# A change to a kernel

A Trainium2 kernel in raw Bass. Each change is traced through the code before it is run; then its result is given, and at the end why.

## The inputs

The reference program's inputs, by name, type and shape:

~~~text
x: float32 [3125, 256]
src: int32 [100000]
dst: int32 [100000]
edge_weight: float32 [100000]
L0_gnn_W: float32 [2, 256, 256]
L0_gnn_attn_l: float32 [2, 256]
L0_gnn_attn_r: float32 [2, 256]
L0_gnn_bias: float32 [2, 256]
L0_ffn_Wg: float32 [256, 8]
L0_ffn_bg: float32 [8]
L0_ffn_W1: float32 [8, 256, 512]
L0_ffn_b1: float32 [8, 512]
L0_ffn_W2: float32 [8, 512, 256]
L0_ffn_b2: float32 [8, 256]
L1_ffn_W_gat: float32 [256, 16]
L1_ffn_att_src: float32 [4, 4]
L1_ffn_att_dst: float32 [4, 4]
L1_ffn_b_gat: float32 [16]
L1_ffn_ln_gamma: float32 [16]
L1_ffn_ln_beta: float32 [16]
L1_ffn_W1: float32 [4, 256, 512]
L1_ffn_b1: float32 [4, 512]
L1_ffn_W2: float32 [4, 512, 256]
L1_ffn_b2: float32 [4, 256]
L1_ffn_edge_index: int32 [2, 65536]
L2_gnn_W_nb: float32 [256, 256]
L2_gnn_b_nb: float32 [256]
L2_gnn_W_self: float32 [256, 256]
L2_gnn_b_self: float32 [256]
L2_ffn_router_w1: float32 [256, 128]
L2_ffn_router_b1: float32 [128]
L2_ffn_router_w2: float32 [128, 6]
L2_ffn_router_b2: float32 [6]
L2_ffn_expert_w1: float32 [6, 256, 256]
L2_ffn_expert_b1: float32 [6, 256]
L2_ffn_expert_w2: float32 [6, 256, 256]
L2_ffn_expert_b2: float32 [6, 256]
L2_ffn_expert_w3: float32 [6, 256, 256]
L2_ffn_expert_b3: float32 [6, 256]
L3_gnn_W: float32 [256, 8, 32]
L3_gnn_att_src: float32 [8, 32]
L3_gnn_att_dst: float32 [8, 32]
L3_gnn_bias: float32 [256]
L3_ffn_router_w: float32 [8, 256]
L3_ffn_w1: float32 [8, 256, 256]
L3_ffn_b1: float32 [8, 256]
L3_ffn_w2: float32 [8, 256, 256]
L3_ffn_b2: float32 [8, 256]
~~~

## The kernel

This version passes the check below. Parts that the changes do not touch are left out, as marked.

~~~python
from contextlib import ExitStack, contextmanager
import concourse.bass as bass
from concourse import mybir
ALU = mybir.AluOpType
ACT = mybir.ActivationFunctionType
F32 = mybir.dt.float32
I32 = mybir.dt.int32
BF16 = mybir.dt.bfloat16
U32 = mybir.dt.uint32
AX = mybir.AxisListType.X
P = 128
D = 256
KT = D // P
LN_EPS = 1e-5
SLOPE = 0.2
U = 5
SLOTS = 8
DIGITS = 4
RING = 4
# ... lines 20 to 36 left out
    def sb(self, name, shape, dt=F32):
        return self.stack.enter_context(self.nc.sbuf_tensor(f"{self.name}_{name}", shape, dt))
    def sem(self, name):
        s = self.nc.alloc_semaphore(f"{self.name}_{name}")
        self.sems.append(s)
        return s
# ... lines 43 to 49 left out
class Ahead:
    def __init__(self, nc, stack, name, w_in, b_in, w_out, b_out):
        self.E, self.HT = w_in.shape[0], w_in.shape[2] // P
        E, HT = self.E, self.HT
        sb = lambda n, shape: stack.enter_context(nc.sbuf_tensor(f"{name}_{n}", shape, F32))
        self.w1, self.w2 = sb("w1", [P, E, KT, HT * P]), sb("w2", [P, E, HT, D])
        self.b1, self.b2 = sb("b1", [P, E, HT]), sb("b2", [P, E, D])
        self.landed, self.count = nc.alloc_semaphore(f"{name}_landed"), 3 + E
# ... lines 58 to 67 left out
        self.eng, self.sem, self.n = eng, sem, 0
# ... lines 69 to 72 left out
    def add(self, ins):
        self.n += 1
        ins.then_inc(self.sem, 1)
# ... lines 76 to 80 left out
def when(eng, c, sem, value):
    eng.wait_ge(sem, value)
    eng.sem_inc(c.passed, 1)
class Graph:
# ... lines 85 to 88 left out
        self.whole = edges // F
# ... lines 90 to 101 left out
    def allot(self, st, NT):
        sb = lambda n, shape, dt=F32: st.sb(f"{self.tag}_{n}", shape, dt)
        sem = lambda n: st.sem(f"{self.tag}_{n}")
# ... lines 105 to 108 left out
        self.info, self.mine = sb("info", [P, NT, 4], I32), sb("mine", [P, NT, 4], I32)
# ... lines 110 to 121 left out
        self.chain, self.loaded, self.cleared = sem("chain"), sem("loaded"), sem("cleared")
# ... lines 123 to 126 left out
        self.asked, self.got, self.filled, self.emptied = (sem(n) for n in ("asked", "got", "filled", "emptied"))
        self.stored, self.stored_too, self.sized, self.padded = (sem(n) for n in ("stored", "stored_too", "sized", "padded"))
def build_graphs(nc, c, m, g, weight, weights_main, wide_row, setting, x):
    NT = c.NT
# ... lines 131 to 138 left out
    with stage(nc, "graphs") as st:
        sb, sem = st.sb, st.sem
        side = WeightRows(st, c, setting, 0)
# ... lines 142 to 191 left out
        with nc.Block() as block:
# ... lines 193 to 222 left out
            def _(sp):
                def rows_of(s, tile, ap):
                    for lo, hi in s.parts:
                        sp.dma_start(tile[lo:hi, :], ap[lo * s.F:hi * s.F].rearrange("(p f) -> p f", f=s.F)).then_inc(s.loaded, 16)
                    if s.rest:
                        sp.dma_start(tile[s.whole:s.whole + 1, 0:s.rest],
                                     ap[s.whole * s.F:s.edges].rearrange("(a f) -> a f", a=1)).then_inc(s.loaded, 16)
# ... lines 230 to 233 left out
                sp.dma_start(before_i[1:1 + behind, :], m.dst[0:behind * F].rearrange("(p f) -> p f", f=F)[:, F - 1:F],
                             allow_slow_non_contiguous=True).then_inc(m.loaded, 16)
# ... lines 236 to 263 left out
                def lists(s, targets):
                    wide = lambda tile: bass.AP(tile[:, :].tensor, tile[:, :].offset, [tile[:, :].ap[0], [SLOTS, s.F // SLOTS], [1, ENTRY]])
                    for tile, target in zip(s.line, targets):
                        sp.dma_start(target.rearrange("(p q) e -> p q e", q=s.F // SLOTS), wide(tile)).then_inc(s.listed, 16)
# ... lines 268 to 298 left out
            def _(dve):
# ... lines 300 to 505 left out
                def sizes_of(s, done):
                    ch, mine, row, units, row_i, scan = s.ch, s.mine, s.row, s.units, s.row_i, s.scan
# ... lines 508 to 599 left out
                dve.wait_ge(m.loaded, 16 * (3 * m.loads + 1))
# ... lines 601 to 606 left out
                dve.wait_ge(g.loaded, 16 * 2 * g.loads)
# ... lines 608 to 680 left out
            def _(pool):
# ... lines 682 to 693 left out
                def order(s):
# ... lines 695 to 700 left out
                    pool.dma_start(s.mine[:, :, :], s.ranked.rearrange("(t p) w -> p t w", p=P)).then_inc(s.mine_in, 16)
                def fetch(s, ways):
                    final_entry = pool.to_reg(s.last_entry)
                    pool.wait_ge(s.listed, 16 * len(s.line))
                    pool.wait_ge(s.sized, 1)
                    n = pool.value_load(s.chunk_i[0:1, 0:1], min_val=1, max_val=s.chunks)
                    with pool.Fori(0, n) as k:
                        when(pool, c, s.asked, k + 1)
                        for t in range(NT):
                            pool.indirect_dma_start(
                                out=s.raw[:, t, :], out_offset=None, in_=s.entries[:, :],
                                in_offset=bass.IndirectOffsetOnAxis(ap=s.at_i[:, t:t + 1].bitcast(U32), axis=0),
                                bounds_check=final_entry, oob_is_err=False).then_inc(s.got, 16)
                        if ways == 3:
                            when(pool, c, s.filled, k + 1)
                            with pool.Fori(0, NT // 3) as h:
                                write_tile(pool, s, h * 3 + 2, s.stored_too)
# ... lines 718 to 739 left out
def prepare(nc, c, name, src, weights, width, norm=True, bias=None, attend=None, transposed=False,
            hidden=None, rows=None, own=None, xn_rows=False, scores=None, neighbours=None, keep_xt=False, add=False, ready=None, lead=False, place=None, kept_rows=None, keep_xn=False, row_bias=None, rectify=False, plus=None, xn_to=None, ahead=None):
    NB = c.NT // U
    H = attend[0] if attend else 0
    N = width + 2 * H
# ... lines 745 to 750 left out
    with stage(nc, name) as st:
        sb, sem = st.sb, st.sem
# ... lines 753 to 755 left out
        xt = sb("xt", [P, 2, U, D]) if not keep_xt else None
        out_rows = sb("rows", [P, c.NT, row_width]) if rows is not None and kept_rows is None else None
# ... lines 758 to 768 left out
        chain_sem, loaded, weighed, flipped_w = (sem(n) for n in ("chain", "loaded", "weighed", "flipped_w"))
        varied, rooted, normed, flipped, turned = (sem(n) for n in ("varied", "rooted", "normed", "flipped", "turned"))
        multiplied, taken, evacuated = (sem(n) for n in ("multiplied", "taken", "evacuated"))
# ... lines 772 to 808 left out
        with nc.Block() as block:
            @block.sync
            def _(sp):
                with nc.allow_non_contiguous_dma(reason="small weights, loaded once"):
                    for tile, source in loads:
                        sp.dma_start(tile, source).then_inc(loaded, 16)
                    if ahead is not None:
                        ahead.load(sp)
                if own is not None and place is None:
# ... lines 818 to 822 left out
                    sp.wait_ge(stored, 16 * NB)
                if xn_to is not None:
                    for i in range(NB):
                        sp.wait_ge(normed, i + 1)
                        sp.dma_start(xn_to[i * (U * P):(i + 1) * (U * P), :].rearrange("(j p) d -> p j d", p=P),
                                     c.xt[:, i * (U * D):(i + 1) * (U * D)].rearrange("p (j d) -> p j d", d=D)).then_inc(stored, 16)
                    sp.wait_ge(stored, 16 * NB)
            @block.vector
            def _(dve):
# ... lines 832 to 853 left out
                def weigh():
                    if loads:
                        dve.wait_ge(loaded, 16 * len(loads))
# ... lines 857 to 872 left out
                def take(i):
                    for j in range(U):
# ... lines 875 to 887 left out
                        dve.sem_inc(taken, 1)
# ... lines 889 to 907 left out
            def _(pe):
# ... lines 909 to 918 left out
                def free(i, j):
                    if i:
                        if vector_reads:
                            pe.wait_ge(taken, (i - 1) * U + j + 1)
# ... lines 923 to 944 left out
                if transposed:
                    pe.wait_ge(loaded, 16 * len(loads))
# ... lines 947 to 994 left out
            def _(pool):
# ... lines 996 to 1011 left out
                pool.wait_ge(spread, (16 if place is None else 32) * c.NT)
def count_neighbours(nc, c, name, table, base_row, counts):
    PAIRS, HI, SUBS = (c.NT + 1) // 2, c.NT, 8
# ... lines 1015 to 1021 left out
    with stage(nc, name) as st:
        sb, sem = st.sb, st.sem
# ... lines 1024 to 1036 left out
        idx_in, taken, listed, flipped, copied = (sem(n) for n in ("idx_in", "taken", "listed", "flipped", "copied"))
# ... lines 1038 to 1046 left out
        def fetch(eng, tile, landed, i, k, units):
            for par in range(2):
                b = eng.value_load(base_row[0:1, bass.ds(i * 2 + par, 1)], min_val=0, max_val=blocks - 2 * UNITS)
                at = (b + k * UNITS) % units
                eng.dma_start(tile[:, par, :].rearrange("p (u s) -> p u s", s=SLOTS),
                              table[bass.ds(at * (P * SLOTS), P * WIDE), 0].rearrange("(u p s) -> p u s", p=P, s=SLOTS)).then_inc(landed, 16)
# ... lines 1053 to 1063 left out
        with nc.Block() as block:
# ... lines 1065 to 1088 left out
            def _(pool):
                units = pool.value_load(base_row[0:1, c.NT:c.NT + 1], min_val=1, max_val=blocks - 2 * UNITS)
                fetch(pool, idx, idx_in, 0, 0, units)
                with pool.Fori(0, PAIRS - 1) as i:
                    when(pool, c, taken, i + 1)
                    fetch(pool, idx, idx_in, i + 1, 0, units)
                trips_n, trips_h = trip_counts(pool), piece_trips(pool)
                with pool.Fori(0, trips_n) as e:
# ... lines 1097 to 1099 left out
                    fetch(pool, idx_x, idx_x_in, i, k, units)
# ... lines 1101 to 1130 left out
            def _(pe):
# ... lines 1132 to 1139 left out
                def products(a, done):
                    for j in range(J):
                        for par in range(2):
                            rows = slice(par * WIDE, (par + 1) * WIDE)
# ... lines 1144 to 1171 left out
            def _(dve):
# ... lines 1173 to 1180 left out
                ch(dve.tensor_tensor(size[:, 0:c.NT], base_f[:, 1:c.NT + 1], base_f[:, 0:c.NT], ALU.subtract))
# ... lines 1182 to 1190 left out
                def split(tile, limit_of, landed, through, free, done):
# ... lines 1192 to 1198 left out
                    if free is not None:
# ... lines 1200 to 1203 left out
                def split_pair(i):
                    split(idx, limits[:, bass.ds(i, 1), 0:2].rearrange("p o k -> p (o k)"), idx_in, i * 32 + 32, taken, listed)
# ... lines 1206 to 1240 left out
                ch(dve.tensor_scalar(limits[:, :, :], limits[:, :, :], float(WIDE), None, ALU.subtract))
                ch(dve.tensor_copy(limit[:, :], limits[:, 0, :]))
                trips_n, trips_s, trips_h = trip_counts(dve), sub_trips(dve), piece_trips(dve)
                with dve.Fori(0, trips_n) as e:
# ... lines 1245 to 1250 left out
                    ch(dve.tensor_scalar(limit[:, :], limit[:, :], float(WIDE), more[:, 0:1], ALU.subtract, ALU.mult))
# ... lines 1252 to 1271 left out
def attend_dense(nc, c, name, counts, rows, own_rows, out, clear):
    RW = D + 2
    HI, G, Q = c.NT, 2, 5
    QH, W = HI // Q, G * P
    NG = (c.NT + G - 1) // G
    LAST, COLS = c.NT - (NG - 1) * G, NG * G
    whole = c.N // P
    SPAN, KEPT = 60.0, 1.0 - SLOPE
    BY_VECTOR = (1, 3)
# ... lines 1281 to 1287 stand in the diff
        far, own_far, inside, own_inside, under = (sb(n, [P, COLS]) for n in ("far", "own_far", "inside", "own_inside", "under"))
        ends, ends_t, ends_d, spans = sb("ends", [P, 2]), sb("ends_t", [2, 1]), sb("ends_d", [2, 2]), sb("spans", [P, 3])
        gap, bands_i = sb("gap", [1, 1]), sb("bands_i", [1, 1], I32)
        upper, lower, top = (sb(n, [P, 1]) for n in ("upper", "lower", "top"))
        er, z, m, self_w, self_low = (sb(n, [P, COLS]) for n in ("er", "z", "m", "self_w", "self_low"))
        factors = sb("factors", [P, 6, COLS])
        den, ref = sb("den", [P, COLS]), sb("ref", [P, COLS])
        has, now, rden = (sb(n, [P, G]) for n in ("has", "now", "rden"))
        fade, mix = sb("fade", [P, 2, G]), sb("mix", [P, 2, G])
# ... lines 1297 to 1303 stand in the diff
        lowered, scaled, factored, faded, finished = (sem(n) for n in ("lowered", "scaled", "factored", "faded", "finished"))
        ps = c.psum
        A, C, B, DD, SA, SC = range(6)
        own = own_rows[:, :].rearrange("p (t w) -> p t w", w=RW)
# ... lines 1308 to 1317 left out
        def bands_of(eng):
            eng.wait_ge(known, 1)
            return eng.value_load(bands_i[0:1, 0:1], min_val=1, max_val=1 << 16)
        with nc.Block() as block:
# ... lines 1322 to 1327 stand in the diff
                    sp.sem_inc(counts_in[q], 16)
                bands = bands_of(sp)
                with sp.Fori(0, bands) as b:
                    with sp.Fori(0, NG) as g:
# ... lines 1332 to 1341 left out
            def _(act):
# ... lines 1343 to 1345 left out
                def diagonals(b, g):
                    n = b * NG + g
                    when(act, c, spread, n + 1)
                    for k in range(G):
                        act.activation(diag[:, k, :], c.ident[:, :], ACT.Copy, scale=factors[:, B, bass.ds(g * G + k, 1)])
                    for k in range(G):
                        ins = act.activation(diag[:, G + k, :], c.ident[:, :], ACT.Copy, scale=factors[:, DD, bass.ds(g * G + k, 1)])
                    ins.then_inc(diagonal, 1)
# ... lines 1354 to 1380 left out
                def group(b, g, first=False, last=False):
# ... lines 1382 to 1384 left out
                    if not last:
                        diagonals(b, g + 1)
# ... lines 1387 to 1391 left out
                    if not first:
                        older(b, g - 1, G)
                with act.Fori(0, bands) as b:
                    for k in range(2):
# ... lines 1396 to 1403 stand in the diff
                        group(b, g)
                    group(b, NG - 1, last=True)
                    fades(b, NG - 1)
                    older(b, NG - 1, LAST)
            @block.tensor
            def _(pe):
# ... lines 1410 to 1412 left out
                pe.wait_ge(ended, 1)
                pe.transpose(ps[0:2, 7, 0:P], ends[:, :], c.ident[:, :]).then_inc(ended_t, 1)
                pe.wait_ge(ended_d, 1)
                pe.matmul(ps[:, 7, P:P + 2], c.ones[0:2, :], ends_d[:, :], start=True, stop=True).then_inc(ended_t, 1)
# ... lines 1417 to 1422 left out
                def products(b, g, q, size):
# ... lines 1424 to 1427 left out
                    for k in range(size):
                        for h in range(QH):
                            at = q * QH + h
                            ins = pe.matmul(sums_of(n, k, D + 1), w[:, at, k * P:(k + 1) * P], all_rows[:, at, 1:RW], start=(at == 0), stop=False)
                    ins.then_inc(multiplied, 1)
                def own_products(b, g, size):
                    n = b * NG + g
                    when(pe, c, selves, n + 1)
                    for k in range(size):
                        ins = pe.matmul(sums_of(n, k, D + 1), self_d[:, k, :], own_rows[:, bass.ds((g * G + k) * RW + 1, D + 1)], start=False, stop=True)
                    ins.then_inc(summed, 1)
                def group(b, g, last=False):
# ... lines 1440 to 1443 left out
                        spreads(b, g + 1)
                    products(b, g, 2, size)
                    products(b, g, 3, size)
                    products(b, g, 4, size)
# ... lines 1448 to 1453 stand in the diff
            @block.vector
# ... lines 1455 to 1461 stand in the diff
                dve.sem_inc(finished, 2)
                ch.add(dve.tensor_reduce(ends[:, 0:1], own[:, :, 0], AX, ALU.max))
                ch(dve.tensor_scalar(own_far[:, 0:HI], own[:, :, 0], -1.0, None, ALU.mult))
                ch(dve.tensor_reduce(ends[:, 1:2], own_far[:, 0:HI], AX, ALU.max))
                dve.sem_inc(ended, 1)
# ... lines 1467 to 1469 left out
                ch.add(dve.memset(far[:, :], 0.0))
# ... lines 1471 to 1476 left out
                dve.wait_ge(ended_t, 1)
                ch(dve.tensor_reduce(ends_t[:, :], ps[0:2, 7, 0:P], AX, ALU.max))
                ch(dve.tensor_scalar(ends_d[:, :], c.ident[0:2, 0:2], ends_t[:, :], None, ALU.mult))
                dve.sem_inc(ended_d, 1)
                dve.wait_ge(ended_t, 2)
                ch(dve.tensor_copy(spans[:, 0:2], ps[:, 7, P:P + 2]))
                ch(dve.tensor_tensor(spans[:, 2:3], spans[:, 0:1], spans[:, 1:2], ALU.add))
                ch(dve.tensor_scalar(gap[:, :], spans[0:1, 2:3], 1.0 / SPAN, 1.0, ALU.mult, ALU.add))
# ... lines 1485 to 1487 left out
                ch(dve.tensor_scalar(own_far[:, 0:HI], own[:, :, 0], spans[:, 0:1], None, ALU.subtract))
# ... lines 1489 to 1496 left out
                def arguments(b):
                    ch(dve.tensor_tensor(top[:, :], spans[:, 0:1], upper[:, :], ALU.add))
# ... lines 1499 to 1502 left out
                    ch(dve.tensor_scalar(factors[:, SA, :], own_far[:, :], upper[:, :], 0.0, ALU.subtract, ALU.min))
# ... lines 1504 to 1506 left out
                    when(dve, c, raised, b * 2 + 1)
                    ch.add(dve.tensor_tensor(self_w[:, :], factors[:, SA, :], factors[:, B, :], ALU.mult))
                    ch(dve.tensor_tensor(self_low[:, :], factors[:, SC, :], factors[:, DD, :], ALU.mult))
# ... lines 1510 to 1517 stand in the diff
                    within(inside[:, :], far[:, :])
                    when(dve, c, raised, b * 2 + 2)
                    ch.join()
# ... lines 1521 to 1538 left out
                def compare(b, g, size):
                    n = b * NG + g
                    mine = bass.ds(g * G, size)
                    has_, now_ = has[:, 0:size], now[:, 0:size]
                    when(dve, c, summed, n + 2)
                    ch(dve.tensor_scalar(has_, dens_of(n, size), 0.0, 0.5, ALU.is_gt, ALU.subtract))
                    ch(dve.scalar_tensor_tensor(now_, has_, -2.0 * START, m[:, mine], ALU.mult, ALU.min))
                    ch(dve.tensor_tensor(now_, now_, ref[:, mine], ALU.max))
                    ch.add(dve.tensor_tensor(fade[:, 0, 0:size], ref[:, mine], now_, ALU.subtract))
                    ch(dve.tensor_tensor(fade[:, 1, 0:size], m[:, mine], now_, ALU.subtract))
                    ch.add(dve.tensor_scalar(fade[:, :, :], fade[:, :, :], 0.0, None, ALU.min))
                    ch(dve.tensor_copy(ref[:, mine], now_))
                    dve.sem_inc(lowered, 1)
                def factor(b, g, size):
                    n = b * NG + g
                    mine = bass.ds(g * G, size)
                    when(dve, c, scaled, n + 1)
                    ch.add(dve.tensor_tensor(mix[:, 0, 0:size], den[:, mine], fade[:, 0, 0:size], ALU.mult))
                    ch(dve.tensor_tensor(mix[:, 1, 0:size], dens_of(n, size), fade[:, 1, 0:size], ALU.mult))
                    ch(dve.tensor_tensor(den[:, mine], mix[:, 0, 0:size], mix[:, 1, 0:size], ALU.add))
                    ch(dve.tensor_scalar(rden[:, 0:size], den[:, mine], 1e-37, None, ALU.max))
# ... lines 1560 to 1602 left out
def attend_features(nc, c, name, counts, base_row, rows, own, neighbours, out):
    HI, G, Q = c.NT, 2, 5
    QH, W = HI // Q, G * P
    NG = (c.NT + G - 1) // G
    whole, ST = c.N // P, 3 * D
# ... lines 1608 to 1610 left out
    with stage(nc, name) as st:
        sb, sem = st.sb, st.sem
# ... lines 1613 to 1623 left out
        seen, mine = sb("seen", [P, 2, G, ST]), sb("mine", [P, 2, G, D])
# ... lines 1625 to 1631 left out
        ended, flipped, gapped, gap_flipped, squared, spread = (sem(n) for n in ("ended", "flipped", "gapped", "gap_flipped", "squared", "spread"))
        deep, deepened = sem("deep"), sem("deepened")
        apart, raised, ready, multiplied = (sem(n) for n in ("apart", "raised", "ready", "multiplied"))
# ... lines 1635 to 1647 left out
        with nc.Block() as block:
            @block.sync
            def _(sp):
                def rows_back(q):
                    last = min((q + 1) * QH, whole)
                    for k, target in enumerate((score_rows, feature_rows)):
                        sp.dma_start(target[:, q * QH:last, :],
                                     rows[q * QH * P:last * P, k * D:(k + 1) * D].rearrange("(t p) w -> p t w", p=P)).then_inc(rows_in[q], 16)
                        if last < (q + 1) * QH:
                            sp.dma_start(target[0:c.N - whole * P, whole, :], rows[whole * P:c.N, k * D:(k + 1) * D]).then_inc(rows_in[q], 16)
# ... lines 1658 to 1676 left out
            def _(pool):
# ... lines 1678 to 1680 left out
                with pool.Fori(0, bands) as b:
                    def loads(b, g, n):
# ... lines 1683 to 1687 left out
                        pool.dma_start(mine[:, bass.ds(at, 1), 0:n, :].rearrange("p o t w -> p (o t) w"),
# ... lines 1689 to 1692 left out
            def _(act):
# ... lines 1694 to 1697 left out
                with act.Fori(0, bands) as b:
                    def parts(q):
                        span = slice(q * QH, (q + 1) * QH)
                        when(act, c, leading, b * Q + (q + 1))
                        act.activation(table[:, 0, span, :], whole_rows[:, :, :], ACT.Copy).then_inc(high_part, 1)
                        if q + 1 < Q:
                            when(act, c, apart, b * Q + (q + 2))
                            act.activation(dist[:, :, :], dist[:, :, :], ACT.Exp).then_inc(raised, 1)
# ... lines 1706 to 1716 left out
                    act.activation(dist[:, :, :], dist[:, :, :], ACT.Exp).then_inc(raised, 1)
# ... lines 1718 to 1737 left out
            def _(pe):
# ... lines 1739 to 1741 left out
                pe.wait_ge(ended, 1)
# ... lines 1743 to 1768 left out
            def _(dve):
# ... lines 1770 to 1800 left out
                dve.sem_inc(ended, 1)
# ... lines 1802 to 1828 left out
                with dve.Fori(0, bands) as b:
                    ch.restart()
                    def distances(q):
                        mine = score_rows[:, q * QH:(q + 1) * QH, :]
# ... lines 1833 to 1903 left out
def attend_heads_beside_experts(nc, c, name, table, base_row, rows, H, bias, tiny, router, w_in, b_in, w_out, b_out, out):
    DH = D // H
    VW = H * (DH + 1)
    RW = D + H
    HALF = SLOTS // 2
    E, HT = w_in.shape[0], w_in.shape[2] // P
    G = 4
# ... lines 1911 to 1914 left out
    with stage(nc, name) as st:
        sb, sem = st.sb, st.sem
        idx = sb("idx", [P, RING, SLOTS], I32)
        got = sb("got", [P, RING * SLOTS * RW])
# ... lines 1919 to 1928 left out
        xt = sb("xt", [P, G, KT, P])
# ... lines 1930 to 1932 left out
        chain_sem, loaded, weights_in, arrived = (sem(n) for n in ("chain", "loaded", "weights_in", "arrived"))
# ... lines 1934 to 1943 left out
        n_loads = 3 + KT + E
# ... lines 1945 to 1969 left out
        with nc.Block() as block:
            @block.sync
            def _(sp):
# ... lines 1973 to 1978 left out
                sp.dma_start(bias_all[:, :], bias.rearrange("(o n) -> o n", o=1).broadcast_to([P, D])).then_inc(loaded, 16)
# ... lines 1980 to 2016 left out
            def _(act):
# ... lines 2018 to 2021 left out
                act.wait_ge(weights_in, 16 * n_loads)
# ... lines 2023 to 2058 left out
            def _(pe):
                pe.sem_inc(used, 2)
                pe.wait_ge(weights_in, 16 * n_loads)
# ... lines 2062 to 2118 left out
            def _(dve):
# ... lines 2120 to 2126 left out
                dve.wait_ge(loaded, 16)
# ... lines 2128 to 2159 left out
                def tile(t, b0, b1, at):
# ... lines 2161 to 2176 left out
                    target = c.x[:, bass.ds(t * D, D)]
# ... lines 2178 to 2187 left out
                def normal_rows(g, size):
# ... lines 2189 to 2195 left out
                    whole = c.x[:, bass.ds(first_of(g, size) * D, size * D)]
# ... lines 2197 to 2231 left out
                def add_biases(g, size):
                    when(dve, c, biased, g + 1)
                    for q in range(-(-size // 2)):
                        n = min(2, size - 2 * q)
                        target = c.x[:, bass.ds((first_of(g, size) + 2 * q) * D, n * D)]
# ... lines 2237 to 2239 left out
                def adds(g, x, size):
                    when(dve, c, used, g * E + (x + 3))
                    for j in range(size):
                        t = first_of(g, size) + j
                        target = c.x[:, bass.ds(t * D, D)]
# ... lines 2245 to 2262 left out
def attend_beside_experts(nc, c, name, table, base_row, rows, own_rows, bias, tiny, place, agg, ahead, y):
    H, DH = 4, 4
    VW = H * DH
    RW = VW + 2 * H
    E, HT = ahead.E, ahead.HT
    C = U
# ... lines 2269 to 2275 left out
    with stage(nc, name) as st:
        sb, sem = st.sb, st.sem
        idx = sb("idx", [P, RING, SLOTS], I32)
        got = sb("got", [P, RING * SLOTS * RW])
# ... lines 2280 to 2293 left out
        chain_sem, loaded, arrived, freed = (sem(n) for n in ("chain", "loaded", "arrived", "freed"))
# ... lines 2295 to 2300 left out
        xt = c.xt[:, :].rearrange("p (t k n) -> p t k n", k=KT, n=P)
# ... lines 2302 to 2304 left out
        with nc.Block() as block:
            @block.sync
            def _(sp):
                sp.dma_start(bias_all[:, :], bias.rearrange("(o n) -> o n", o=1).broadcast_to([P, VW])).then_inc(loaded, 16)
                sp.dma_start(self_all[:, :, :], own_rows.rearrange("(t p) w -> p t w", p=P)).then_inc(loaded, 16)
                sp.dma_start(last_row[:, :], rows[c.N - 1:c.N, :].broadcast_to([P, RW])).then_inc(loaded, 16)
# ... lines 2311 to 2419 left out
            def _(dve):
# ... lines 2421 to 2425 left out
                dve.wait_ge(loaded, 16 * 3)
# ... lines 2427 to 2452 left out
                for r in range(c.NT // U):
                    turn_of = slice(r * U, (r + 1) * U)
# ... lines 2455 to 2521 left out
def combine(nc, c, name, y, E):
    C = U
    turns = c.NT // C
    DEEP = 4
    with stage(nc, name) as st:
        sb, sem = st.sb, st.sem
# ... lines 2528 to 2531 left out
        with nc.Block() as block:
# ... lines 2533 to 2546 left out
            def _(dve):
                ch = Chain(dve, chain_sem)
                dve.sem_inc(freed, DEEP)
                with dve.Fori(0, turns) as i:
                    ch.restart()
                    for a in range(DEEP):
                        when(dve, c, landed[a], (i + 1) * 16)
                        for j in range(C):
                            t = i * C + j
                            target = c.x[:, bass.ds(t * D, D)]
# ... lines 2557 to 2560 left out
class WeightRows:
    def __init__(self, st, c, setting, t, room=ENTRY):
        sb = st.sb
# ... lines 2564 to 2573 left out
        self.chunks = setting.entries.shape[0] // SLOTS + 1
    def fetch(self, pool):
        n = pool.value_load(self.set.wide_row[0:1, 0:1], min_val=1, max_val=self.chunks)
        last_entry = pool.to_reg(self.last)
        with pool.Fori(0, n) as b:
            when(pool, self.c, self.asked, b + 1)
            for tile, source in ((self.raw, self.set.entries), (self.raw_w, self.set.weights)):
                pool.indirect_dma_start(
                    out=tile[:, :], out_offset=None, in_=source[:, :],
                    in_offset=bass.IndirectOffsetOnAxis(ap=self.at_i[:, 0:1].bitcast(U32), axis=0),
                    bounds_check=last_entry, oob_is_err=False).then_inc(self.entries_in, 16)
    def clear(self, dve, ch):
# ... lines 2586 to 2593 left out
        ch(dve.scalar_tensor_tensor(self.off[:, :], at[:, :], float(SLOTS), c.first[:, t, 0:1], ALU.mult, ALU.subtract))
# ... lines 2595 to 2643 left out
def gate(nc, c, name, E, mode, agg=None, gamma=None, beta=None):
    NT = c.NT
    with stage(nc, name) as st:
        sb, sem = st.sb, st.sem
        s, t1, oh1, oh2 = (sb(n, [P, NT, E]) for n in ("s", "t1", "oh1", "oh2"))
        m1, m2, i1, u, z, w1, w2 = (sb(n, [P, NT]) for n in ("m1", "m2", "i1", "u", "z", "w1", "w2"))
        chain_sem, shifted, exped, loaded = sem("chain"), sem("shifted"), sem("exped"), sem("loaded")
        if agg is not None:
            W = 16
# ... lines 2653 to 2658 left out
        with nc.Block() as block:
            @block.sync
            def _(sp):
                if agg is not None:
                    for tile, v in ((gam, gamma), (bet, beta)):
                        sp.dma_start(tile[:, :], v.rearrange("(o n) -> o n", o=1).broadcast_to([P, 16])).then_inc(loaded, 16)
            @block.vector
            def _(dve):
                ch = Chain(dve, chain_sem)
                if agg is not None:
# ... lines 2669 to 2673 left out
                    ch(dve.tensor_tensor(cen[:, :, :], a3, sp16(u[:, :]), ALU.subtract))
# ... lines 2675 to 2681 left out
                    dve.wait_ge(loaded, 32)
# ... lines 2683 to 2689 left out
                if mode in ("softmax2", "normalised"):
                    ch(dve.tensor_reduce(m1[:, :], s[:, :, :], AX, ALU.max))
                    ch(dve.tensor_tensor(t1[:, :, :], s[:, :, :], sp3(m1[:, :]), ALU.subtract))
# ... lines 2693 to 2711 left out
                if mode in ("softmax", "softmax2"):
                    ch(dve.tensor_tensor(u[:, :], m2[:, :], m1[:, :], ALU.subtract))
# ... lines 2714 to 2728 left out
            def _(act):
                n = 0
                if agg is not None:
# ... lines 2732 to 2742 left out
def route_experts(nc, c, name, E, two_softmax, func, layers, routed, done, setting=None):
    inner, (w_last, b_last) = layers[:-1], layers[-1]
    C = 2
    W = C * P
    NT, NL = c.NT, len(inner)
    sizes = [w.shape[2] // P for w, _ in inner]
    at_layer = [sum(sizes[:l]) for l in range(NL)]
    HT, per_turn = sizes[-1], sum(sizes)
    NB = NT // U
    most = (2 * NT * P + E * (W - 1)) // W
    Q, PART, HI = 2 * NT, 10, C * (most + 1)
# ... lines 2754 to 2756 left out
    with stage(nc, name) as st:
        sb, sem = st.sb, st.sem
# ... lines 2759 to 2763 left out
        w = [sb(f"w{l}", [P, E, wl.shape[1] // P, wl.shape[2]]) for l, (wl, _) in enumerate(inner)]
        wl_sb = sb("w_last", [P, E, HT, D])
        b = [sb(f"b{l}", [P, E, sizes[l]]) for l in range(NL)]
        b_sb = sb("b_last", [P, E, D])
        h = [sb(f"h{l}", [P, sizes[l], W]) for l in range(NL)]
        xin, xt, y = sb("xin", [P, C, D]), sb("xt", [P, KT, W]), sb("y", [P, C, D])
# ... lines 2770 to 2775 left out
        got = sb("got", [P, NT * D])
        warmed, warm = sb("warmed", [P, 1]), sem("warm")
        chain_sem, loaded, shifted, exped = (sem(n) for n in ("chain", "loaded", "shifted", "exped"))
        masked, counted, placed = (sem(n) for n in ("masked", "counted", "placed"))
        marked, scaled, joined, pointed, finished = (sem(n) for n in ("marked", "scaled", "joined", "pointed", "finished"))
        xin_in, flipped, copied, product, hidden = (sem(n) for n in ("xin_in", "flipped", "copied", "product", "hidden"))
        used, evacuated, stored, sent = (sem(n) for n in ("used", "evacuated", "stored", "sent"))
        if setting is not None:
# ... lines 2784 to 2790 stand in the diff
        sp3 = lambda ap: ap.unsqueeze(2).broadcast_to([P, NT, E])
        each = lambda ap: ap.unsqueeze(1).broadcast_to([P, NT, E])
        flat = lambda ap: ap.rearrange("p t e -> p (t e)")
# ... lines 2794 to 2803 left out
        with nc.Block() as block:
            @block.sync
            def _(sp):
# ... lines 2807 to 2817 stand in the diff
                    when(sp, c, stored, (turn + 1) * (16 * C))
                    sp.sem_inc(sent, 1)
                sp.sem_inc(finished, 1)
                for i in range(NB):
                    sp.dma_start(c.xt[:, i * U * D:(i + 1) * U * D].rearrange("p (j d) -> p j d", d=D),
                                 done[i * U * P:(i + 1) * U * P, :].rearrange("(j p) d -> p j d", p=P)).then_inc(taken[i], 16)
# ... lines 2824 to 2831 stand in the diff
                        pool.indirect_dma_start(
                            out=xin[:, j, :], out_offset=None, in_=routed[:, :],
# ... lines 2834 to 2839 stand in the diff
                    gather(turn + 2)
                    when(pool, c, evacuated, turn + 2)
                    for j in range(C):
                        pool.indirect_dma_start(
# ... lines 2844 to 2848 left out
            def _(act):
                if two_softmax:
# ... lines 2851 to 2857 left out
                if two_softmax:
# ... lines 2859 to 2862 left out
                act.wait_ge(loaded, 16 * n_loads)
                def body(e, turn):
                    for l in range(NL):
# ... lines 2866 to 2871 left out
                for i in range(NB):
                    act.dma_start(got[:, i * U * D:(i + 1) * U * D].rearrange("p (j d) -> p j d", d=D),
                                  done[(NT + i * U) * P:(NT + (i + 1) * U) * P, :].rearrange("(j p) d -> p j d", p=P)).then_inc(taken[i], 16)
            @block.tensor
            def _(pe):
# ... lines 2877 to 2892 left out
                def body(e, turn):
                    for l in range(NL):
                        for m in range(sizes[l]):
# ... lines 2896 to 2899 left out
                            for k in range(kn):
                                if l and m == 0:
                                    when(pe, c, hidden, turn * per_turn + (at_layer[l - 1] + k + 1))
                                ins = pe.matmul(ps[:, q, 0:W], w[l][:, e, k, m * P:(m + 1) * P], xt[:, k, :] if l == 0 else h[l - 1][:, k, :],
# ... lines 2904 to 2907 left out
                    for m in range(HT):
# ... lines 2909 to 2911 left out
                        for j in range(C):
                            ins = pe.matmul(ps[:, 5 + j, 0:D], h[-1][:, m, j * P:(j + 1) * P], wl_sb[:, e, m, :], start=(m == 0), stop=(m == HT - 1))
                    ins.then_inc(used, 1)
                pe.wait_ge(loaded, 16 * n_loads)
                transposes(0)
                turns(pe, body)
                if setting is not None:
                    pe.wait_ge(filled, 1)
                    for k in range(KT):
                        for n in range(KT):
                            ins = pe.transpose(ps[:, k, n * P:(n + 1) * P], setting.wt[:, n, k * P:(k + 1) * P], c.ident[:, :])
                    ins.then_inc(flipped_w, 1)
            @block.vector
            def _(dve):
# ... lines 2926 to 2930 left out
                if two_softmax:
                    ch(dve.tensor_reduce(m1[:, :], s[:, :, :], AX, ALU.max))
                    ch(dve.tensor_tensor(t1[:, :, :], s[:, :, :], sp3(m1[:, :]), ALU.subtract))
# ... lines 2934 to 2970 left out
                ch(dve.tensor_tensor(flat(rank[:, :, :]), flat(now[:, :, :]), ps[:, 6, 0:NT * E], ALU.subtract))
# ... lines 2972 to 2984 left out
                for k in range(PARTS):
                    mine = slice(k * PART, (k + 1) * PART)
                    if k >= 2:
                        dve.wait_ge(joined, k - 1)
                    ch.add(dve.tensor_tensor(at_hi[:, k % 2, :, :], c.iota[:, 0:HI].unsqueeze(1).broadcast_to([P, PART, HI]),
                                             hi_lo[:, 0, mine].unsqueeze(2).broadcast_to([P, PART, HI]), ALU.is_equal))
                    ch.add(dve.tensor_tensor(at_lo[:, k % 2, :, :], c.iota[:, 0:P].unsqueeze(1).broadcast_to([P, PART, P]),
                                             hi_lo[:, 1, mine].unsqueeze(2).broadcast_to([P, PART, P]), ALU.is_equal))
# ... lines 2993 to 3008 left out
                if two_softmax:
                    ch(dve.tensor_tensor(u[:, :], m2[:, :], m1[:, :], ALU.subtract))
# ... lines 3011 to 3015 left out
                def turned(turn):
# ... lines 3017 to 3019 left out
                    ch(dve.tensor_copy(xt[:, :, :].rearrange("p k n -> p (k n)"), ps[:, 4, :]))
                    dve.sem_inc(copied, 1)
                def body(e, turn):
                    ch.restart()
                    turned(turn + 1)
                    if setting is not None:
                        side.place_some(dve, ch, turn * EACH, EACH)
# ... lines 3027 to 3029 left out
                    for j in range(C):
                        ch.add(dve.tensor_tensor(y[:, j, :], ps[:, 5 + j, 0:D], b_sb[:, e, :], ALU.add))
                    ch.join()
                    dve.sem_inc(evacuated, 1)
                if setting is not None:
                    side.begin(dve, ch)
                ch.restart()
                dve.wait_ge(loaded, 16 * n_loads)
                turned(0)
                turns(dve, body)
                ch.restart()
                if setting is not None:
                    dve.sem_inc(filled, 1)
# ... lines 3043 to 3058 stand in the diff
    c.N = a["x"].shape[0]
    c.NT = -(-c.N // P)
    NT = c.NT
    rows_of = lambda w: nc.dram_tensor(f"rows_{w}_{nc.next_id()}", (c.N, w), F32, kind="Internal").ap()
# ... lines 3063 to 3065 left out
    with ExitStack() as ctx:
        def sb(name, shape, dt=F32):
            return ctx.enter_context(nc.sbuf_tensor(name, shape, dt))
        c.x = sb("x", [P, NT * D])
        c.xt = sb("xt", [P, NT * D])
# ... lines 3071 to 3075 left out
        c.ident, c.before, c.ones = sb("ident", [P, P]), sb("before", [P, P]), sb("ones", [P, P])
# ... lines 3077 to 3081 left out
        c.node, c.place = sb("node", [P, NT], I32), sb("place", [P, NT], I32)
# ... lines 3083 to 3091 left out
        setting = Core()
        setting.wide_row, setting.wmat, setting.wt = wide_row, wmat, sb("wt", [P, KT, D])
# ... lines 3094 to 3117 left out
        setting.entries, setting.weights = entries_main, weights_main
# ... lines 3119 to 3121 left out
        build_graphs(nc, c, main_graph, gate_graph, a["edge_weight"].bitcast(I32), weights_main, wide_row, setting, a["x"])
        by_block = lambda w: w.rearrange("(k p) n -> p k n", p=P)
        count_neighbours(nc, c, "count", table_main, base_main, counts)
        for l in range(2):
            rows = rows_of(D + 2)
            with nc.sbuf_tensor(f"own_rows_{l}", [P, NT * (D + 2)], F32) as own_rows:
                prepare(nc, c, f"l0p{l}", c.xt if l else c.x, by_block(a["L0_gnn_W"][l]), D, norm=(l == 0), rectify=(l == 1),
                        attend=(1, a["L0_gnn_attn_l"][l], a["L0_gnn_attn_r"][l]), rows=rows, lead=True, kept_rows=own_rows,
                        row_bias=a["L0_gnn_bias"][l])
                attend_dense(nc, c, f"l0a{l}", counts, rows, own_rows, c.xt, l == 0)
        prepare(nc, c, "l0f", c.x, by_block(a["L0_ffn_Wg"]), 8, plus=c.xt, bias=[(0, a["L0_ffn_bg"])], scores=c.lg, keep_xn=True, xn_to=routed)
        route_experts(nc, c, "l0e", 8, False, ACT.Gelu, [(a["L0_ffn_W1"], a["L0_ffn_b1"]), (a["L0_ffn_W2"], a["L0_ffn_b2"])], routed, done,
                      setting=setting)
        y = nc.dram_tensor("l1_y", (4, NT * P, D), F32, kind="Internal").ap()
        rows, own = rows_of(16 + 8), own_of(16 + 8)
# ... lines 3137 to 3145 left out
        rows, own = rows_of(2 * D), own_of(2 * D)
        prepare(nc, c, "l2p", c.x, (a["L2_gnn_W_self"], a["L2_gnn_W_nb"]), 2 * D, transposed=True,
                bias=[(0, a["L2_gnn_b_self"]), (D, a["L2_gnn_b_nb"])], rows=rows, own=own, xn_rows=True, neighbours=c.xt)
        attend_features(nc, c, "l2a", counts, base_main, rows, own, c.xt, c.x)
# ... lines 3150 to 3154 left out
        rows = rows_of(D + 8)
# ... lines 3156 to 3175 left out
~~~

## The check

Each version is built for the chip and then run in the instruction-level simulator with its race detector on. The run must end, and the outputs must be finite and agree with the reference within bounds. A version can fail by a data race, a semaphore race, a deadlock, NaN or inf, wrong values, a read of memory that it has not written, or a refusal by the build. The simulator fills memory that was never written with NaN and refuses most reads of bytes that still belong to an earlier tile.

## Change 1, to the kernel above

~~~diff
--- before.py
+++ after.py
@@ -1281,7 +1281,7 @@
     assert HI == Q * QH and COLS == c.NT + 1
     with stage(nc, name) as st:
         sb, sem = st.sb, st.sem
-        all_rows = sb("all_rows", [P, HI, RW])
+        all_rows, all_el = sb("all_rows", [P, HI, RW]), sb("all_el", [P, HI])
         held = sb("held", [P, 2, HI, W])
         w, low = sb("w", [P, HI, W]), sb("low", [P, 2, QH * W])
         diag, self_d = sb("diag", [P, 2 * G, P]), sb("self_d", [P, G, P])
@@ -1297,7 +1297,7 @@
         warmed, warm = sb("warmed", [P, 1]), sem("warm")
         chain_sem, cleared, loaded, known = (sem(n) for n in ("chain", "cleared", "loaded", "known"))
         counts_in = [sem(f"counts_in_{q}") for q in range(Q)]
-        ended, ended_t, ended_d = sem("ended"), sem("ended_t"), sem("ended_d")
+        ended, ended_t, ended_d, el_in = sem("ended"), sem("ended_t"), sem("ended_d"), sem("el_in")
         apart, raised, selfed, cut, emptied = (sem(n) for n in ("apart", "raised", "selfed", "cut", "emptied"))
         diagonal, spread, selves, lifted, joined = (sem(n) for n in ("diagonal", "spread", "selves", "lifted", "joined"))
         weighed, multiplied, summed = (sem(n) for n in ("weighed", "multiplied", "summed"))
@@ -1322,6 +1322,9 @@
             @block.sync
             def _(sp):
                 sp.wait_ge(cleared, 1)
+                with nc.allow_non_contiguous_dma(reason="one score per node"):
+                    sp.dma_start(all_el[:, 0:whole], rows[0:whole * P, 0].rearrange("(t p) -> p t", p=P)).then_inc(el_in, 16)
+                    sp.dma_start(all_el[0:c.N - whole * P, whole:whole + 1], rows[whole * P:c.N, 0:1]).then_inc(el_in, 16)
                 sp.dma_start(all_rows[:, 0:whole, :], rows[0:whole * P, :].rearrange("(t p) w -> p t w", p=P)).then_inc(loaded, 16)
                 sp.dma_start(all_rows[0:c.N - whole * P, whole, :], rows[whole * P:c.N, :]).then_inc(loaded, 16)
                 for q in range(Q):
@@ -1396,8 +1399,9 @@
                         when(act, c, apart, b * 2 + k + 1)
                         part = factors[:, 2:6, :] if k == 0 else factors[:, 0:2, :]
                         act.activation(part, part, ACT.Exp).then_inc(raised, 1)
+                        if k == 0:
+                            diagonals(b, 0)
                     when(act, c, selfed, b + 1)
-                    diagonals(b, 0)
                     when(act, c, cut, b + 1)
                     group(b, 0, first=True)
                     with act.Fori(1, NG - 1) as g:
@@ -1448,6 +1452,7 @@
                     own_products(b, g, size)
                 with pe.Fori(0, bands) as b:
                     spreads(b, 0)
+                    pe.wait_ge(loaded, 32)
                     with pe.Fori(0, NG - 1) as g:
                         group(b, g)
                     group(b, NG - 1, last=True)
@@ -1455,7 +1460,8 @@
             def _(dve):
                 ch = Chain(dve, chain_sem)
                 dve.memset(warmed[:, :], 0.0).then_inc(warm, 1)
-                ch(dve.memset(all_rows[:, whole, :], 0.0))
+                ch.add(dve.memset(all_rows[:, whole, :], 0.0))
+                ch(dve.memset(all_el[:, whole:whole + 1], 0.0))
                 dve.sem_inc(cleared, 1)
                 dve.sem_inc(weighed, 2 * Q)
                 dve.sem_inc(joined, 2)
@@ -1510,8 +1516,8 @@
                     ch(dve.tensor_tensor(self_w[:, :], self_w[:, :], self_low[:, :], ALU.max))
                     ch(dve.tensor_tensor(self_w[:, :], self_w[:, :], own_inside[:, :], ALU.mult))
                     dve.sem_inc(selfed, 1)
-                    dve.wait_ge(loaded, 32)
-                    ch(dve.tensor_scalar(far[:, 0:HI], all_rows[:, :, 0], spans[:, 0:1], None, ALU.subtract))
+                    dve.wait_ge(el_in, 32)
+                    ch(dve.tensor_scalar(far[:, 0:HI], all_el[:, :], spans[:, 0:1], None, ALU.subtract))
                     ch(dve.tensor_scalar(factors[:, A, :], far[:, :], upper[:, :], 0.0, ALU.subtract, ALU.min))
                     ch(dve.tensor_scalar(factors[:, C, :], factors[:, A, :], SLOPE, None, ALU.mult))
                     dve.sem_inc(apart, 1)
@@ -2784,7 +2790,7 @@
             side = WeightRows(st, c, setting, KT - 1, EACH * span)
             filled, flipped_w = sem("filled"), sem("flipped_w")
         taken = [sem(f"taken_{i}") for i in range(NB)]
-        n_loads = NL * (1 + E) + 1 + E
+        n_loads = NL * (1 + E) + 2
         ps = c.psum
         lg = c.lg[:, :].rearrange("p (t e) -> p t e", e=8)[:, :, 0:E]
         io = c.iota[:, 0:E].unsqueeze(1).broadcast_to([P, NT, E])
@@ -2807,11 +2813,11 @@
                 with nc.allow_non_contiguous_dma(reason="biases, one column per block"):
                     for l, (wl, bl) in enumerate(inner):
                         sp.dma_start(w[l][:, :, :, :], wl.rearrange("e (k p) n -> p e k n", p=P)).then_inc(loaded, 16)
+                    sp.dma_start(wl_sb[:, :, :, :], w_last.rearrange("e (k p) n -> p e k n", p=P)).then_inc(loaded, 16)
+                    for l, (wl, bl) in enumerate(inner):
                         for e in range(E):
                             sp.dma_start(b[l][:, e, :], bl[e, :].rearrange("(k p) -> p k", p=P)).then_inc(loaded, 16)
-                    sp.dma_start(wl_sb[:, :, :, :], w_last.rearrange("e (k p) n -> p e k n", p=P)).then_inc(loaded, 16)
-                    for e in range(E):
-                        sp.dma_start(b_sb[:, e, :], b_last[e, :].rearrange("(o n) -> o n", o=1).broadcast_to([P, D])).then_inc(loaded, 16)
+                    sp.dma_start(b_sb[:, :, :], b_last.rearrange("(o e) n -> o e n", o=1).broadcast_to([P, E, D])).then_inc(loaded, 16)
                 total = total_of(sp)
                 sp.sem_inc(sent, 1)
                 with sp.Fori(0, total) as turn:
@@ -2824,8 +2830,6 @@
             @block.gpsimd
             def _(pool):
                 last_row, last_done = pool.to_reg(NT * P - 1), pool.to_reg(2 * NT * P - 1)
-                if setting is not None:
-                    side.fetch(pool)
                 def gather(turn):
                     when(pool, c, pointed, turn + 1)
                     for j in range(C):
@@ -2834,6 +2838,8 @@
                             in_offset=bass.IndirectOffsetOnAxis(ap=taking[:, j:j + 1].bitcast(U32), axis=0),
                             bounds_check=last_row, oob_is_err=False).then_inc(xin_in, 16)
                 gather(0)
+                if setting is not None:
+                    side.fetch(pool)
                 gather(1)
                 total = total_of(pool)
                 with pool.Fori(0, total) as turn:
@@ -3043,16 +3049,18 @@
                     dve.wait_ge(flipped_w, 1)
                     for k in range(KT):
                         ch.add(dve.tensor_copy(setting.wmat[:, k, :], ps[:, k, 0:D]))
-                for t in range(NT):
+                for i in range(NB if not two_softmax else 0):
+                    dve.wait_ge(taken[i], 16 * 2)
+                    turn_of = slice(i * U * D, (i + 1) * U * D)
+                    ch(dve.tensor_tensor(got[:, turn_of], got[:, turn_of], c.xt[:, turn_of], ALU.add))
+                    ch(dve.tensor_tensor(c.x[:, turn_of], got[:, turn_of], c.x[:, turn_of], ALU.add))
+                for t in range(NT if two_softmax else 0):
                     if t % U == 0:
                         dve.wait_ge(taken[t // U], 16 * 2)
                     target = c.x[:, t * D:(t + 1) * D]
                     for weight, rows in ((w1, c.xt), (w2, got)):
                         mine = rows[:, t * D:(t + 1) * D]
-                        if two_softmax:
-                            ch(dve.scalar_tensor_tensor(target, mine, weight[:, t:t + 1], target, ALU.mult, ALU.add))
-                        else:
-                            ch(dve.tensor_tensor(target, mine, target, ALU.add))
+                        ch(dve.scalar_tensor_tensor(target, mine, weight[:, t:t + 1], target, ALU.mult, ALU.add))
                 ch.join()
 def gnn_transformer_kernel(nc, a, out):
     c = Core()
~~~

### Trace

1. The diff in order.
 - `attend_dense` declares `all_el` [P, HI] and a semaphore `el_in`.
 - SP issues two score DMAs into `all_el` ahead of the `all_rows` loads.
 - ACT moves `diagonals(b, 0)` from after the `selfed` wait to right after the k = 0 Exp. This touches `factors`, `diag`, `spread` and `diagonal`.
 - PE gains `pe.wait_ge(loaded, 32)` after `spreads(b, 0)`.
 - DVE adds a memset of column `whole` of `all_el`, and the first memset becomes `ch.add`.
 - DVE computes `far` from `all_el` behind `el_in` instead of from `all_rows` behind `loaded`.
 - `route_experts` changes `n_loads`, reorders the loads, and fetches `b_sb` in one DMA.
 - Pool's `side.fetch` moves behind `gather(0)`.
 - The final accumulation works on U tiles at a time for one mode.

2. `all_el`: who writes it before the read? `rows[0:whole * P, 0]` viewed as "(t p) -> p t" gives [P, whole], the shape of `all_el[:, 0:whole]`. The tail is [N - whole*P, 1] on both sides. The memset covers column `whole` on all 128 partitions, so rows past N hold 0.0, as in the old column 0. DVE's `ch.add` raises the count once and `ch(...)` adds another, with the join before `dve.sem_inc(cleared, 1)`. SP waits for `cleared` before any of these DMAs. Two DMAs of 16 give exactly 32, the value DVE awaits, and an intermediate count cannot pass. The bytes are all written and ordered.

3. `all_rows` without DVE's wait: does a reader start early? The printed matmul reader is `all_rows[:, at, 1:RW]` in `products`. PE waits for `loaded` 32 before the first `group(b, g)`. The semaphore has two contributions of 16 and is never lowered in the printed lines, so the same wait passes in later bands. `spreads(b, 0)` stands before that wait; its body is left out, but its role is to spread the diagonals. Nothing printed shows it reading `all_rows`.

4. ACT order for b = 0. The new stream is: wait `apart` >= 1; `act.activation(part, part, ACT.Exp).then_inc(raised, 1)` with `part = factors[:, 2:6, :]`; then `diagonals(0, 0)`; then wait `apart` >= 2; then the Exp over `factors[:, 0:2, :]`. With `A, C, B, DD, SA, SC = range(6)`, B = 2 and DD = 3, so the Exp writes both planes that `diagonals` reads.

5. Does anything order that write before the reads? `diagonals` starts with `when(act, c, spread, n + 1)`, and n = b * NG + g = 0, so the wait is `spread` >= 1. Then `diag[:, 0, :]` is produced with `scale=factors[:, B, bass.ds(0, 1)]`. The value read is what the Exp just before it stores. The Exp raises only `raised`, and ACT does not wait on `raised`. Column 0 of plane 2 is inside the Exp's output, so the bytes overlap.

6. Could `spread` >= 1 imply that the Exp has completed? The diagonals of group 0 must be built before PE can spread them, so the first unit of `spread` cannot come from a product of this group; it has to be an initial credit for the free `diag` buffer. For b = 1, n = NG, and `spread` >= NG + 1 is met with the spread of the previous band's last group plus the credit. That unit too is older than the b = 1 Exp. A middle band behaves the same, as does the last band. So `spread` guards the reuse of `diag` and not the freshness of `factors`.

7. How was it ordered before? The old sequence had `when(act, c, selfed, b + 1)` ahead of `diagonals(b, 0)`. DVE waits `raised` >= b * 2 + 1, computes `self_w` and `self_low` from planes SA, B, SC and DD, and then does `dve.sem_inc(selfed, 1)`. The path was Exp completion, `raised`, DVE, `selfed`, ACT. The moved call loses that path, since the `selfed` wait now follows it.

8. Is ACT's queue order enough? The Trainium skill's VectorE page reports that without a semaphore a same-engine dependent read goes stale, and names the ScalarE case of an accumulator output used as the next op's `scale`. Here the producer is an ordinary Exp output rather than an accumulator, yet the consumer is exactly a `scale` pointer operand read at the start of the next instruction. ScalarE's strict FIFO fixes the issue order; the skill's ScalarE page has back-to-back ACTIVATEs overlapping by about 93 ns. The kernel's own `Chain` joins on DVE treat same-engine dependences the same way. Between Exp and the first read stand only a sequencer wait and `sem_inc(passed)`, neither of which is a completion signal. The read is unordered against the write, in every band.

9. Does the move cause a cycle? `diagonals(b, 0)` needs only older spreads; DVE's path to `apart` 2 needs `raised` 1 and `el_in`. Nothing there waits for the diagonals, so no deadlock arises.

10. `n_loads`: for NL = 1, E = 8 the old count is 9 + 1 + 8 = 18. The new DMAs are 1 for `w`, 1 for `wl_sb`, 8 for `b`, 1 for `b_sb`: 11. The new formula gives 1 * 9 + 2 = 11. The broadcast source is [P, E, D], matching `b_sb`.

11. Pool order: `gather(0)` now waits `pointed` >= 1 before `side.fetch`. DVE calls `side.begin` after the routing. Should `pointed` 1 be raised only after a `begin` that waits for fetched entries, a cycle would exist; the line raising `pointed` is left out, so this stays undecided. The old code ran the whole fetch before any gather, hence the fetch needs no turn.

12. The final sums wait for 32 on `taken[i]` (one DMA from SP, one from ACT, 16 each). Each `ch(...)` joins, so `got` is complete before it is added into `c.x`. The regrouped addition differs by rounding only.

13. Weighing: the loads, counts and sums hold up. The unordered Exp-to-`scale` read on ACT occurs in the first dense attention stage, ahead of `route_experts`, and on every schedule. The race detector is expected to report it at the first band's diagonals.

Verdict before the run: it fails with a data race (chance of passing: 6 in 100).

### Result

The version failed with a data race.

~~~text
RaceCondition: Single-core race (core 0)
READ(l0a0_factors) without proper synchronization with prior op WRITE(l0a0_factors) which is Activation instruction #254, but this READ is only synchronized with Activation instructions through #252.
Prior Instruction I-5424 : ACT Activation out=[dt.float32@l0a0_factors_set+52:[[156, 128], [1, 104]]] in=[dt.float32@l0a0_factors_set+52:[[156, 128], [1, 104]], 0, 1, 0] func=ActivationFunctionType.Exp  update:S[l0a0_raised]++1
Current Instruction I-5431 : ACT Activation out=[dt.float32@l0a0_diag_set:[[512, 128], [1, 128]]] in=[dt.float32@ident_set:[[128, 128], [1, 128]], 0, dt.float32@l0a0_factors_set+52:[[156, 128], [1, 1]], 0] func=ActivationFunctionType.Copy 
~~~

## Trying a fix

Steps 4 to 8 found this fault. I-5424, Activation #254, is the k = 0 Exp, writing 104 elements from `factors` +52. I-5431 is the Copy into `diag`, whose `scale` reads +52, column 0 of plane B; it is synchronized only through #252.

~~~diff
--- before.py
+++ after.py
@@ -1401,4 +1401,5 @@
                         act.activation(part, part, ACT.Exp).then_inc(raised, 1)
                         if k == 0:
+                            when(act, c, raised, b * 2 + 1)
                             diagonals(b, 0)
                     when(act, c, selfed, b + 1)
~~~

Each band raises `raised` twice, so `b * 2 + 1` is reached only when this band's k = 0 Exp completes. The k = 1 increment follows the wait on ACT, so it is no semaphore race, and no new cycle arises. The early diagonals stay. Remaining risks are a left-out reader of `all_rows` and the unprinted `pointed` and `side.begin` order behind the moved `side.fetch`; both look moderate. Chance of passing: 80 in 100.

The patched version passed the check.

The run confirms that the added wait cures the fault; the patched version was not run on a chip. The early call stays. By the printed lines, calling `diagonals(b, 0)` after the `apart` wait for `b * 2 + 2` should also serve, since DVE waits for `raised` before it gives the second `apart` of the band; the first one is raised in left-out lines, and that form was not run. The forecast's doubts about `all_rows` and `pointed` rested on left-out lines; no race or cycle appeared there.

## Why change 1 failed

The rule, from the message and in agreement with the Trainium skill's VectorE page, is that a same-engine read after write on ScalarE or VectorE needs a completion wait or an explicit drain. Before the change the `selfed` wait protected these lines, because DVE raises `selfed` only after it has waited for that band's first `raised`.

A chip is likely harmed as well. The skill reports stale reads of a ScalarE accumulator output used as the next op's `scale`; this exact form, an ordinary output, is not run.

The trace in hindsight. The trace's verdict was right. The deciding steps 4 to 8 hold.

Step 6 inferred the initial `spread` credit from left-out lines, and the message agrees that the `spread` wait did not order the read after the Exp. Step 3 rested on the unseen body of `spreads`, and step 11 left the order of `pointed` and `side.fetch` undecided. The patched version keeps both changes, so the simulator finds no race or cycle there; that settles nothing about the chip. The count of 11 loads in step 10 recounts correctly.

To carry over. When an instruction is moved ahead of a wait, check whether that wait also proved completion of an earlier write, on the same engine or another, whose bytes the instruction reads through any operand, a pointer `scale` included.
